# A change to a kernel

A Trainium2 kernel in raw Bass. Each change is traced through the code before it is run; then its result is given, and at the end why.

## The inputs

The reference program's inputs, by name, type and shape:

~~~text
L0_attn_x: float32 [8, 1024, 512]
L0_attn_time_decay: float32 [512]
L0_attn_time_first: float32 [512]
L0_attn_time_mix_k: float32 [1, 1, 512]
L0_attn_time_mix_v: float32 [1, 1, 512]
L0_attn_time_mix_r: float32 [1, 1, 512]
L0_attn_Wk: float32 [512, 512]
L0_attn_Wv: float32 [512, 512]
L0_attn_Wr: float32 [512, 512]
L0_attn_Wo: float32 [512, 512]
L0_ffn_scores: float32 [2048, 8]
L0_ffn_expert_weights: float32 [2048, 2]
L0_ffn_top_experts: int32 [2048, 2]
L0_ffn_w1: float32 [512, 4096]
L0_ffn_w2: float32 [4096, 512]
L0_c: float32 [8, 512]
L0_wmod: float32 [512, 3072]
~~~

## The kernel

This version passes the check below. Parts that the changes do not touch are left out, as marked.

~~~python
from contextlib import ExitStack
import concourse.bass as bass
from concourse import mybir
P = 128
F32 = mybir.dt.float32
F32R = mybir.dt.float32r
ALU = mybir.AluOpType
ACT = mybir.ActivationFunctionType
EPS = 1e-5
LN_EXP_SET = 6
NEG_HUGE = -1e38
GATE_FLOOR = 0.25
B, T, C = 8, 1024, 512
CT = C // P
ST = 512
TT_ = ST // P
STEPS = B * T // ST
NTOK = 2048
FT = 4
FH = 4096
GROUPS = FH // (FT * P)
CHUNKS = NTOK // ST
TOKT = NTOK // P
MK, MV, MR, MO = range(4)
SPLIT = 2
SCALE1, SHIFT1, SCALE2, SHIFT2 = range(4)
def attention(nc, io, per, scratch, out):
    with ExitStack() as ctx:
        def sb(name, shape, dt=F32):
            return ctx.enter_context(nc.sbuf_tensor(name, shape, dt))
        def sem(name):
            return ctx.enter_context(nc.semaphore(name))
        xin = sb("xin", [P, 2, TT_, C])
        xres = sb("xres", [P, TT_, C])
# ... lines 35 to 58 left out
        proj = [ctx.enter_context(nc.psum_tensor(f"proj{m}", [P, 2, ST], F32)) for m in range(3)]
        misc = ctx.enter_context(nc.psum_tensor("misc", [P, 2, ST], F32))
# ... lines 61 to 104 left out
        mod2_rows_ready = sem("mod2_rows_ready")
        mod2_in_psum = sem("mod2_in_psum")
        mod2_ready = sem("mod2_ready")
        wt_in_psum = sem("wt_in_psum")
        wt_hi_ready = sem("wt_hi_ready")
        wt_lo_ready = sem("wt_lo_ready")
        wt_even = sem("wt_even")
        wt_odd = sem("wt_odd")
        x_loaded = [sem("x_loaded0"), sem("x_loaded1")]
        xres_loaded = sem("xres_loaded")
        gate_loaded = sem("gate_loaded")
        out_stored = sem("out_stored")
        mod_ready = sem("mod_ready")
        bn_ready = sem("bn_ready")
        mv_ready = sem("mv_ready")
        lnv_ready = sem("lnv_ready")
        rstd_ready = sem("rstd_ready")
        nmr_ready = sem("nmr_ready")
        xn_ready = sem("xn_ready")
        xnT_in_psum = sem("xnT_in_psum")
        shift_ready = sem("shift_ready")
# ... lines 126 to 155 left out
        logm_ready = sem("logm_ready")
        inv_ready = sem("inv_ready")
        num_ready = sem("num_ready")
        y_ready = sem("y_ready")
        o_in_psum = sem("o_in_psum")
        wo_ready = sem("wo_ready")
        res_ready = sem("res_ready")
        x_rows = io["x"].rearrange("(s t p) c -> s p t c", t=TT_, p=P)
        out_rows = out.rearrange("(s t p) c -> s p t c", t=TT_, p=P)
        block = ctx.enter_context(nc.Block())
        def over_batches(eng, batch):
            batch(0, first=True, last=False)
            with eng.Fori(1, B - 1) as b:
                batch(b, first=False, last=False)
            batch(B - 1, first=False, last=True)
        @block.sync
        def _(sp):
            def load_x(b, h):
                s = b * 2 + h
                sp.dma_start(xin[:, h], x_rows[bass.ds(s, 1)].rearrange("o p t c -> (o p) t c")
                             ).then_inc(x_loaded[h], 16)
            def load_gate(b):
                sp.dma_start(gate[:], scratch["gates"][0, bass.ds(b, 1), :].to_broadcast([P, C])
                             ).then_inc(gate_loaded, 16)
            def residual(step, wait_stored):
                if wait_stored:
                    sp.wait_ge(out_stored, step * 16)
                sp.dma_start(xres[:], x_rows[bass.ds(step, 1)].rearrange("o p t c -> (o p) t c")
                             ).then_inc(xres_loaded, 16)
                sp.wait_ge(res_ready, step * 4 + 4)
                sp.dma_start(out_rows[bass.ds(step, 1)].rearrange("o p t c -> (o p) t c"), xres[:]
                             ).then_inc(out_stored, 16)
            sp.dma_start(c_in, io["c"]).then_inc(c_loaded, 16)
            for i, name in enumerate(("mix_k", "mix_v", "mix_r", "decay", "first")):
                sp.dma_start(chan_rows[i * CT:(i + 1) * CT, :], io[name].rearrange("(c p) -> c p", p=P)
                             ).then_inc(chan_loaded, 16)
            wmod_rows = io["wmod"].rearrange("(k p) n -> p k n", p=P)
            for m, name in enumerate(("Wk", "Wv", "Wr", "Wo")):
                if m == 2:
                    load_x(0, 0)
                    sp.dma_start(wmod1, wmod_rows[:, :, 0:2 * C]).then_inc(wmod1_loaded, 16)
                sp.dma_start(w_raw[m], io[name].rearrange("(t p) c -> p t c", p=P)).then_inc(w_loaded[m], 16)
            load_x(0, 1)
            sp.dma_start(wmod_ga, wmod_rows[:, :, 2 * C:3 * C]).then_inc(wmod_ga_loaded, 16)
# ... lines 200 to 202 left out
            def batch(b, first, left):
                for h in range(2):
                    s = b * 2 + h
                    if first and h == 1:
                        sp.wait_ge(gate_rows_ready, 1)
                        sp.dma_start(scratch["gates"].rearrange("g b c -> b g c"), gate_rows).then_inc(gates_stored, 16)
                        sp.wait_ge(gates_stored, 16)
                        load_gate(b)
                    if not first and h == 0:
                        sp.wait_ge(wo_ready, b * 4)
                        load_gate(b)
                    if left > h:
                        sp.wait_ge(xnT_in_psum, s * 4 + 8)
                        load_x(b + 1 + h, 1 - h)
                    if left == 0 and h == 0:
                        sp.wait_ge(xnT_in_psum, STEPS * 4)
                        sp.dma_start(wmod2.rearrange("p k q c -> p k (q c)"), wmod_rows[:, :, 3 * C:5 * C]
                                     ).then_inc(wmod2_loaded, 16)
                    if not (first and h == 0):
                        residual(s - 1, not first)
            batch(0, True, 2)
            with sp.Fori(1, B - 2) as b:
                batch(b, False, 2)
            batch(B - 2, False, 1)
            batch(B - 1, False, 0)
            step = STEPS - 1
            sp.wait_ge(out_stored, step * 16)
            sp.dma_start(xres[:], x_rows[step]).then_inc(xres_loaded, 16)
            for t in range(TT_):
                sp.wait_ge(res_ready, step * 4 + t + 1)
                sp.dma_start(out_rows[step, :, t], xres[:, t]).then_inc(out_stored, 16)
            sp.wait_ge(out_stored, (step + TT_) * 16)
        @block.gpsimd
        def _(pool):
            pool.memset(per["ident"][:], 0.0).then_inc(ident_zero, 1)
            pool.memset(per["eps"][:], EPS).then_inc(eps_ready, 1)
            pool.wait_ge(ident_zero, 1)
            pool.affine_select(out=per["ident"][:], in_=per["ident"][:], compare_op=ALU.not_equal, fill=1.0, base=0,
                               pattern=[[-1, P]], channel_multiplier=1).then_inc(ident_ready, 1)
        @block.scalar
        def _(act):
            def transposed_weights(m):
                for c in range(0, CT, 1 if m < SPLIT else 2):
                    act.wait_ge(wt_in_psum, 4 * m + c + 1)
                    if m < SPLIT:
                        nc.scalar.activation(per["wT_hi"][:, m, c, :], proj[2][:, c % 2], ACT.Copy
                                             ).then_inc(wt_hi_ready, 1)
                    else:
                        nc.scalar.activation(per["wT"][:, m - SPLIT, c, :], proj[2][:, 0], ACT.Copy
                                             ).then_inc(wt_even, 1)
            def rstd_of(s):
                act.wait_ge(mv_ready, s * 4 + 4)
                nc.scalar.activation(lnv[:], mv[:, :, 1], ACT.Ln, bias=per["eps"][:, 0:1]).then_inc(lnv_ready, 1)
                act.wait_ge(lnv_ready, s + 1)
                nc.scalar.activation(rstd[:], lnv[:], ACT.Exp, scale=-0.5).then_inc(rstd_ready, 1)
            def normalise(s, h):
                act.wait_ge(nmr_ready, s + 1)
                for t in range(TT_):
                    nc.scalar.activation(xin[:, h, t], xin[:, h, t], ACT.Identity, bias=nmr[:, t:t + 1],
                                         scale=rstd[:, t:t + 1]).then_inc(xn_ready, 1)
            def modulate(s, b, cs, first_step):
                act.wait_ge(mod_ready, b + 1)
                act.wait_ge(shift_ready, s + 1)
                if not first_step:
                    act.wait_ge(mixsum_ready, s * 12)
                for c in cs:
                    act.wait_ge(xnT_in_psum, s * 4 + c + 1)
                    nc.scalar.activation(hT[:, c, 1:ST + 1], misc[:, c % 2], ACT.Identity,
                                         bias=mod[:, SHIFT1, c:c + 1], scale=mod[:, SCALE1, c:c + 1]
                                         ).then_inc(hT_ready, 1)
# ... lines 273 to 284 left out
            def mix_leading(s, m, old):
                if old:
                    act.wait_ge(in_psum[m], s * 2)
                for k in range(0, CT, 2):
                    act.wait_ge(mixsum_ready, s * 12 + 4 * m + k + 2)
                    nc.scalar.activation(mix_hi[:, m, k:k + 2], mix[m][:, k:k + 2], ACT.Copy).then_inc(mixhi_ready, 1)
            def evacuate_kv(u, q, m, old):
                act.wait_ge(in_psum[m], u + 1)
                if old and m == 0:
                    act.wait_ge(kp_ready, u)
                if old and m == 1:
                    act.wait_ge(y_ready, u - 1)
                nc.scalar.activation(kb if m == 0 else vb[:, q], proj[m][:], ACT.Copy
                                     ).then_inc(k_ready if m == 0 else v_ready, 1)
            def evacuate_r(u, old):
                act.wait_ge(in_psum[2], u + 1)
                if old:
                    act.wait_ge(logm_ready, u)
                nc.scalar.activation(mb, proj[2][:], ACT.Relu, scale=-1.0).then_inc(m_ready, 1)
                nc.scalar.activation(eb, proj[2][:], ACT.Abs).then_inc(absr_ready, 1)
                act.wait_ge(absr_ready, u + 1)
                nc.scalar.activation(eb, eb, ACT.Exp, scale=-1.0).then_inc(eb_ready, 1)
            def state_weights(u, p):
                act.wait_ge(kp_ready, u + 1)
                for i in range(2):
                    c = 2 * p + i
                    nc.scalar.activation(e1[:, i], kp[:, i], ACT.Relu, bias=per["neg_w"][:, c:c + 1]
                                         ).then_inc(e1_arg, 1)
                    nc.scalar.activation(ha[:, i], kp[:, i], ACT.Relu, bias=per["w"][:, c:c + 1], scale=-1.0
                                         ).then_inc(ha_arg, 1)
                act.wait_ge(e1_arg, u * 2 + 2)
                nc.scalar.activation(e1[:], e1[:], ACT.Exp, scale=-1.0).then_inc(e1_ready, 1)
                act.wait_ge(ha_arg, u * 2 + 2)
                nc.scalar.activation(ha[:], ha[:], ACT.Exp, scale=-1.0).then_inc(ha_ready, 1)
            def output_weights(u, p, old):
                if old:
                    act.wait_ge(y_ready, u)
                for i in range(2):
                    c = 2 * p + i
                    nc.scalar.activation(ga[:, i], kp[:, i], ACT.Relu, bias=per["neg_u"][:, c:c + 1], scale=-1.0
                                         ).then_inc(ga_arg, 1)
                    nc.scalar.activation(gb[:, i], kp[:, i], ACT.Relu, bias=per["chan"][:, 4, c:c + 1]
                                         ).then_inc(gb_arg, 1)
                act.wait_ge(ga_arg, u * 2 + 2)
                nc.scalar.activation(ga[:], ga[:], ACT.Exp, scale=-1.0).then_inc(ga_ready, 1)
                act.wait_ge(gb_arg, u * 2 + 2)
                nc.scalar.activation(gb[:], gb[:], ACT.Exp, scale=-1.0).then_inc(gb_ready, 1)
            def log_den(u):
                act.wait_ge(full_den_ready, u + 1)
                nc.scalar.activation(ga[:], ga[:], ACT.Ln).then_inc(log_ready, 1)
            def inverse(u):
                act.wait_ge(logm_ready, u + 1)
                nc.scalar.activation(ga[:], ga[:], ACT.Exp, scale=-1.0).then_inc(inv_ready, 1)
            act.add_instruction(mybir.InstLoadActFuncSet(name=nc.get_next_instruction_name(),
                                                         act_func_set_id=LN_EXP_SET, ins=[], outs=[]))
            act.wait_ge(cT_in_psum, 1)
            nc.scalar.activation(silu_exp[:], cT_ps, ACT.Exp, scale=-1.0).then_inc(c_exp_ready, 1)
# ... lines 342 to 348 left out
            act.wait_ge(mod_rows_in_psum, 1)
            nc.scalar.activation(mod_rows[:, 0], proj[1][0:B, 0], ACT.Copy).then_inc(mod_rows_ready, 1)
            modulate(0, 0, range(CT), True)
            mixprods(0, 0, range(CT), False)
# ... lines 353 to 364 left out
            def batch(b, first, last):
                for h in range(2):
                    s = b * 2 + h
                    u = b * 4 + 2 * h
                    ahead = not (last and h == 1)
                    nb = b + h
                    behind = not (first and h == 0)
                    if ahead:
                        modulate(s + 1, nb, range(0, 2), False)
                    evacuate_r(u, behind)
                    if ahead:
                        mixprods(s + 1, 0, range(0, 2), True)
                    log_den(u)
                    evacuate_kv(u + 1, 1, 0, True)
                    if ahead:
                        modulate(s + 1, nb, range(2, 4), False)
                    inverse(u)
                    if ahead:
                        mixprods(s + 1, 0, range(2, 4), True)
                    state_weights(u + 1, 1)
                    if ahead:
                        mix_leading(s + 1, 0, True)
                    evacuate_kv(u + 1, 1, 1, behind)
                    if ahead:
                        mixprods(s + 1, 1, range(CT), True)
                    output_weights(u + 1, 1, True)
                    if ahead:
                        mix_leading(s + 1, 1, True)
                    if not last:
                        rstd_of(s + 2)
                    evacuate_r(u + 1, True)
                    if ahead:
                        evacuate_kv(u + 2, 0, 0, True)
                        mixprods(s + 1, 2, range(CT), True)
                    log_den(u + 1)
                    if not last:
                        normalise(s + 2, h)
                    inverse(u + 1)
                    if ahead:
                        state_weights(u + 2, 0)
                        evacuate_kv(u + 2, 0, 1, True)
                        output_weights(u + 2, 0, True)
            over_batches(act, batch)
            for q in range(2):
                act.wait_ge(mod2_rows_in_psum, q + 1)
                nc.scalar.activation(mod2_rows[:, q], proj[0][0:B, q], ACT.Copy).then_inc(mod2_rows_ready, 1)
        @block.tensor
        def _(pe):
            def transposes(s, h, cs, old):
                pe.wait_ge(xn_ready, s * 4 + 4)
                for c in cs:
                    if c >= 2:
                        pe.wait_ge(hT_ready, s * 4 + c - 1)
                    elif old:
                        pe.wait_ge(res_ready, s * 4 - 9 + c)
                    for t in range(TT_):
                        last = nc.tensor.transpose(misc[:, c % 2, t * P:(t + 1) * P], xin[:, h, t, c * P:(c + 1) * P],
                                                   per["ident"][:])
                    last.then_inc(xnT_in_psum, 1)
            def project(s, h, p, u, ms, old):
                for m in ms:
                    if m < SPLIT:
                        pe.wait_ge(mixlo_ready, s * 2 * SPLIT + 2 * m + 2)
                    else:
                        pe.wait_ge(mixsum_ready, s * 12 + 4 * m + 4)
                    if old:
# ... lines 431 to 443 left out
                    last.then_inc(in_psum[m], 1)
            def out_project(s, b, h, ts, ahead):
                pe.wait_ge(wo_ready, b * 4 + 4)
                pe.wait_ge(y_ready, s * 2 + 2)
                for t in ts:
                    if t >= 2:
                        pe.wait_ge(res_ready, s * 4 + t - 1)
                    elif ahead:
                        pe.wait_ge(hT_ready, s * 4 + 8 + t + 3)
                    else:
                        pe.wait_ge(res_ready, s * 4 - 1 + t)
                    for c in range(CT):
                        last = nc.tensor.matmul(misc[:, t % 2], yT[:, h, c, t * P:(t + 1) * P], wo_ga[:, c],
                                                start=(c == 0), stop=(c == CT - 1))
                    last.then_inc(o_in_psum, 1)
            def transpose_weights(m):
                pe.wait_ge(w_loaded[m], 16)
# ... lines 461 to 470 left out
            def modulation(dest, w, col):
                for k in range(CT):
                    last = nc.tensor.matmul(dest, siluT[:, k, :], w[:, k, col * C:(col + 1) * C], start=(k == 0),
                                            stop=(k == CT - 1))
                return last
            def gates():
                pe.wait_ge(hT_ready, 8)
                pe.wait_ge(wmod_ga_loaded, 16)
                modulation(misc[0:B, 0], wmod_ga, 0)
                pe.wait_ge(wmod_gb_loaded, 16)
                modulation(misc[0:B, 1], wmod_gb, 0).then_inc(gates_in_psum, 1)
            pe.wait_ge(ident_ready, 1)
            pe.wait_ge(chan_loaded, 80)
# ... lines 484 to 512 left out
            def batch(b, first, last):
                for h in range(2):
                    s = b * 2 + h
                    u = b * 4 + 2 * h
                    ahead = not (last and h == 1)
                    if ahead:
                        if first:
                            pe.wait_ge(hT_ready, s * 4 + 4)
                        if first and h == 1:
                            pe.wait_ge(gates_taken, 3)
                        transposes(s + 1, 1 - h, range(0, 2), not first)
                    project(s, h, 1, u + 1, range(0, 1), True)
                    if ahead:
                        transposes(s + 1, 1 - h, range(2, 4), not first)
                    project(s, h, 1, u + 1, range(1, 3), True)
                    behind = not (first and h == 0)
                    if behind:
                        out_project(s - 1, b - 1 + h, 1 - h, range(0, 2), ahead)
                    else:
                        gates()
                    if ahead:
                        project(s + 1, 1 - h, 0, u + 2, range(0, 1), True)
                    if behind:
                        out_project(s - 1, b - 1 + h, 1 - h, range(2, 4), ahead)
                    if ahead:
                        project(s + 1, 1 - h, 0, u + 2, range(1, 3), True)
            over_batches(pe, batch)
            pe.wait_ge(wmod2_loaded, 16)
            pe.wait_ge(k_ready, STEPS * 2)
            for q in range(2):
                for k in range(CT):
                    last = nc.tensor.matmul(proj[0][0:B, q], siluT[:, k, :], wmod2[:, k, 1 - q], start=(k == 0),
                                            stop=(k == CT - 1))
                last.then_inc(mod2_rows_in_psum, 1)
            pe.wait_ge(v_ready, STEPS * 2)
            pe.wait_ge(mod2_rows_ready, 2)
            for q in range(2):
# ... lines 550 to 555 left out
        def _(dve):
            def stats(s, h, x_count, ts, old):
                if old:
                    dve.wait_ge(lnv_ready, s)
                dve.wait_ge(x_loaded[h], x_count)
                for t in ts:
                    nc.vector.bn_stats(bn6[:, t], xin[:, h, t]).then_inc(bn_ready, 1)
            def aggregate():
                for t in range(TT_):
                    nc.vector.bn_aggr(mv[:, t], bn6[:, t]).then_inc(mv_ready, 1)
            def neg_mean_rstd(s, old):
                if old:
                    dve.wait_ge(xn_ready, s * 4)
                dve.wait_ge(mv_ready, s * 4 + 4)
                dve.wait_ge(rstd_ready, s + 1)
                nc.vector.scalar_tensor_tensor(out=nmr[:], in0=mv[:, :, 0], scalar=-1.0, in1=rstd[:],
                                               op0=ALU.mult, op1=ALU.mult).then_inc(nmr_ready, 1)
            def shift(s, h, first_step):
                if not first_step:
                    dve.wait_ge(mixsum_ready, s * 12)
                if h == 0:
                    nc.vector.memset(hT[:, :, 0], 0.0).then_inc(shift_ready, 1)
                else:
                    dve.wait_ge(hT_ready, s * 4)
                    nc.vector.tensor_copy(hT[:, :, 0], hT[:, :, ST]).then_inc(shift_ready, 1)
            def batch_mod(b, wait_free):
                if wait_free:
                    dve.wait_ge(hT_ready, b * 8)
                nc.vector.tensor_copy(mod[:], per["modT"][:, bass.ds(b, 1), 0:2, :].rearrange("p o q c -> p (o q) c")
                                      ).then_inc(mod_ready, 1)
            def add_shifted(s, m, cs):
                for c in cs:
                    if m == 0 and c == 0:
                        dve.wait_ge(shift_ready, s + 1)
                    dve.wait_ge(mixprod_ready, s * 12 + 4 * m + c + 1)
                    nc.vector.scalar_tensor_tensor(out=mix[m][:, c], in0=hT[:, c, 0:ST],
                                                   scalar=per["one_less_mix"][:, m, c:c + 1], in1=mix[m][:, c],
                                                   op0=ALU.mult, op1=ALU.add).then_inc(mixsum_ready, 1)
            def mix_rest(s, m, ks):
                for k in ks:
                    dve.wait_ge(mixhi_ready, s * 2 * SPLIT + 2 * m + k // 2 + 1)
                    nc.vector.tensor_tensor(mix_lo[:, m, k:k + 2], mix[m][:, k:k + 2], mix_hi[:, m, k:k + 2],
                                            ALU.subtract).then_inc(mixlo_ready, 1)
            def state_start(u, p, h):
                st = state[:, p]
                if h == 0:
                    nc.vector.memset(st[:, 0, :, 0], NEG_HUGE).then_inc(init_ready, 1)
                    nc.vector.memset(st[:, 1:3, :, 0], 0.0).then_inc(init_ready, 1)
                else:
                    nc.vector.tensor_copy(st[:, 0, :, 0], st[:, 0, :, ST]).then_inc(init_ready, 1)
                    nc.vector.tensor_copy(st[:, 1:3, :, 0], st[:, 1:3, :, ST]).then_inc(init_ready, 1)
            def running_max(u, p):
                st = state[:, p]
                dve.wait_ge(k_ready, u + 1)
                dve.wait_ge(init_ready, u * 2 + 2)
                for i in range(2):
                    c = 2 * p + i
                    nc.vector.tensor_tensor_scan(st[:, 0, i, 1:ST + 1], per["w"][:, c:c + 1].to_broadcast([P, ST]),
                                                 kb[:, i], st[:, 0, i, 0:1], ALU.add, ALU.max
                                                 ).then_inc(max_ready, 1)
                dve.wait_ge(max_ready, u * 2 + 2)
                nc.vector.tensor_tensor(kp[:], kb[:], st[:, 0, :, 0:ST], ALU.subtract).then_inc(kp_ready, 1)
            def denominator_states(u, p):
                st = state[:, p]
                dve.wait_ge(ha_ready, u + 1)
                dve.wait_ge(e1_ready, u + 1)
                for i in range(2):
                    nc.vector.tensor_tensor_scan(st[:, 2, i, 1:ST + 1], e1[:, i], ha[:, i], st[:, 2, i, 0:1],
                                                 ALU.mult, ALU.add).then_inc(den_state, 1)
            def weighted_values(u, q):
                dve.wait_ge(v_ready, u + 1)
                dve.wait_ge(den_state, u * 2 + 2)
                nc.vector.tensor_tensor(ha[:], ha[:], vb[:, q], ALU.mult).then_inc(e2v_ready, 1)
            def numerator_states(u, p):
                st = state[:, p]
                dve.wait_ge(e2v_ready, u + 1)
                for i in range(2):
                    nc.vector.tensor_tensor_scan(st[:, 1, i, 1:ST + 1], e1[:, i], ha[:, i], st[:, 1, i, 0:1],
                                                 ALU.mult, ALU.add).then_inc(num_state, 1)
            def outputs(u, p, q):
                st = state[:, p]
                dve.wait_ge(e2v_ready, u + 1)
                dve.wait_ge(ga_ready, u + 1)
                nc.vector.tensor_tensor(vb[:, q], ga[:], vb[:, q], ALU.mult).then_inc(n2_ready, 1)
                dve.wait_ge(gb_ready, u + 1)
                dve.wait_ge(num_state, u * 2 + 2)
                state_part = gb.rearrange("p (o i) t -> p o i t", o=1).to_broadcast([P, 2, 2, ST])
                nc.vector.tensor_tensor(state_bufs[:], state_part, st[:, 1:3, :, 0:ST], ALU.mult
                                        ).then_inc(state_out, 1)
            def denominator(u):
                dve.wait_ge(state_out, u + 1)
                nc.vector.tensor_tensor(ga[:], ga[:], ha[:], ALU.add).then_inc(den_ready, 1)
            def full_denominator(u, q):
                dve.wait_ge(eb_ready, u + 1)
                dve.wait_ge(den_ready, u + 1)
                nc.vector.scalar_tensor_tensor(out=ga[:], in0=eb, scalar=1.0, in1=ga[:], op0=ALU.add,
                                               op1=ALU.mult).then_inc(full_den_ready, 1)
                dve.wait_ge(n2_ready, u + 1)
                nc.vector.tensor_tensor(vb[:, q], vb[:, q], e1[:], ALU.add).then_inc(num_ready, 1)
            def log_plus_m(u):
                dve.wait_ge(log_ready, u + 1)
                dve.wait_ge(m_ready, u + 1)
                nc.vector.tensor_tensor(ga[:], ga[:], mb, ALU.add).then_inc(logm_ready, 1)
            def output(u, p, q, h, s, wait_free):
                if wait_free:
                    dve.wait_ge(o_in_psum, s * 4 - 4)
                dve.wait_ge(num_ready, u + 1)
                dve.wait_ge(inv_ready, u + 1)
                nc.vector.tensor_tensor(yT[:, h, 2 * p:2 * p + 2], vb[:, q], ga[:], ALU.mult).then_inc(y_ready, 1)
            def gate_projection(b):
                dve.wait_ge(o_in_psum, b * 8)
                dve.wait_ge(gate_loaded, b * 16 + 16)
                for c in range(CT):
                    nc.vector.tensor_tensor(wo_ga[:, c], per["wT"][:, MO - SPLIT, c], gate[:], ALU.mult
                                            ).then_inc(wo_ready, 1)
            def residual(step, ts):
                for t in ts:
                    dve.wait_ge(o_in_psum, step * 4 + t + 1)
                    dve.wait_ge(xres_loaded, step * 16 + 16)
                    nc.vector.tensor_tensor(xres[:, t], misc[:, t % 2], xres[:, t], ALU.add).then_inc(res_ready, 1)
            def transposed_weights(m):
                if m < SPLIT:
                    for c in range(CT):
                        dve.wait_ge(wt_hi_ready, 4 * m + c + 1)
                        nc.vector.tensor_tensor(per["wT_lo"][:, m, c, :], proj[2][:, c % 2], per["wT_hi"][:, m, c, :],
                                                ALU.subtract).then_inc(wt_lo_ready, 1)
                else:
                    for c in range(1, CT, 2):
                        dve.wait_ge(wt_in_psum, 4 * m + c + 1)
                        nc.vector.tensor_copy(per["wT"][:, m - SPLIT, c, :], proj[2][:, 1]).then_inc(wt_odd, 1)
            def modulation_rows(ps, first_row, done):
                for q in range(2):
                    nc.vector.tensor_scalar(per["modT"][:, :, first_row + q, :].rearrange("p b c -> p c b"), ps[:, q],
                                            1.0 - q, None, ALU.add).then_inc(done, 1)
            dve.wait_ge(chan_in_psum, 1)
            nc.vector.tensor_copy(per["chan"][:].rearrange("p i c -> p (i c)"), chan_ps).then_inc(chan_ready, 1)
            dve.wait_ge(c_exp_ready, 1)
            nc.vector.tensor_scalar(silu_den[:], silu_exp[:], 1.0, None, ALU.add).then_inc(silu_step, 1)
            dve.wait_ge(silu_step, 1)
            nc.vector.reciprocal(silu_rec[:], silu_den[:]).then_inc(silu_step, 1)
            dve.wait_ge(silu_step, 2)
            nc.vector.tensor_tensor(siluT[:], cT_ps, silu_rec[:], ALU.mult).then_inc(silu_step, 1)
            dve.wait_ge(chan_ready, 1)
            nc.vector.tensor_scalar(per["one_less_mix"][:], per["chan"][:, 0:3, :], -1.0, 1.0, ALU.mult, ALU.add
                                    ).then_inc(const_ready, 1)
            nc.vector.tensor_scalar(per["neg_u"][:], per["chan"][:, 4, :], -1.0, None, ALU.mult
# ... lines 702 to 731 left out
            def gates():
                dve.wait_ge(gates_in_psum, 1)
                nc.vector.tensor_scalar(gate_rows, misc[0:B], 0.0, 2.0, ALU.is_ge, ALU.mult).then_inc(gates_taken, 1)
                nc.vector.tensor_scalar(gate_abs, misc[0:B], -1.0, None, ALU.mult).then_inc(gates_taken, 1)
                dve.wait_ge(gates_taken, 2)
                nc.vector.scalar_tensor_tensor(out=gate_abs, in0=gate_abs, scalar=GATE_FLOOR, in1=misc[0:B],
                                               op0=ALU.max, op1=ALU.max).then_inc(gates_taken, 1)
                dve.wait_ge(gates_taken, 3)
                nc.vector.scalar_tensor_tensor(out=gate_rows, in0=gate_rows, scalar=1.0, in1=gate_abs,
                                               op0=ALU.subtract, op1=ALU.mult).then_inc(gate_rows_ready, 1)
            def batch(b, first, last):
                for h in range(2):
# ... lines 744 to 755 left out
                    if not last:
                        stats(s + 2, h, b * 16 + 32, range(3, TT_), True)
                    numerator_states(u, 0)
                    outputs(u, 0, 0)
# ... lines 760 to 775 left out
                        aggregate()
                    if ahead:
                        mix_rest(s + 1, 0, (0,))
                    weighted_values(u + 1, 1)
                    if ahead:
                        mix_rest(s + 1, 0, (2,))
                    numerator_states(u + 1, 1)
                    if ahead:
                        add_shifted(s + 1, 1, range(CT))
                    if behind:
                        residual(s - 1, range(0, 2))
                    if ahead:
                        mix_rest(s + 1, 1, (0, 2))
                    if not last:
                        neg_mean_rstd(s + 2, True)
                    outputs(u + 1, 1, 1)
                    if ahead:
                        state_start(u + 2, 0, 1 - h)
                        add_shifted(s + 1, 2, range(0, 1))
                    denominator(u + 1)
                    if ahead:
                        add_shifted(s + 1, 2, range(1, 2))
                    full_denominator(u + 1, 1)
                    if ahead:
                        add_shifted(s + 1, 2, range(2, 4))
                    log_plus_m(u + 1)
                    if ahead:
                        running_max(u + 2, 0)
                    output(u + 1, 1, 1, h, s, not first)
                    if behind:
                        residual(s - 1, range(2, 4))
                    else:
                        gates()
            over_batches(dve, batch)
            dve.wait_ge(mod2_in_psum, 1)
            modulation_rows(mod2_ps, SCALE2, mod2_ready)
            residual(STEPS - 1, range(TT_))
def ffn(nc, io, per, out):
    with ExitStack() as ctx:
        def sb(name, shape, dt=F32):
            return ctx.enter_context(nc.sbuf_tensor(name, shape, dt))
        def sem(name):
            return ctx.enter_context(nc.semaphore(name))
        xT_hi = sb("xT_hi", [P, CT, NTOK], F32R)
        xT_lo = sb("xT_lo", [P, CT, NTOK], F32R)
        w1_hi = sb("w1_hi", [P, 2, CT, FT * P], F32R)
# ... lines 822 to 836 left out
        gate = wraw[:, 0:2]
        x1 = sb("x1", [P, 2, TT_, C])
        up = ctx.enter_context(nc.psum_tensor("up", [P, FT, ST], F32))
        down = ctx.enter_context(nc.psum_tensor("down", [P, TT_, C], F32))
        x_tile_loaded = [sem(f"ffn_x_tile_loaded{t}") for t in range(TT_)]
        x_loaded = [sem(f"ffn_x_loaded{c}") for c in range(CHUNKS)]
        ew_loaded = sem("ew_loaded")
# ... lines 844 to 875 left out
        JOBS = 2 * CHUNKS
        TURNS = GROUPS // 2
        def over_turns(eng, turn):
            turn(0, True, False)
            with eng.Fori(1, TURNS - 1) as it:
                turn(it, False, False)
            turn(TURNS - 1, False, True)
        @block.sync
        def _(sp):
            for t in range(TT_):
                sp.dma_start(y[:, t], rows[:, t]).then_inc(x_tile_loaded[t], 16)
            sp.dma_start(wraw[:], w_rows[0][0]).then_inc(wraw_loaded[0], 16)
            for c in range(1, CHUNKS):
                sp.dma_start(y[:, 4 * c:4 * c + 4], rows[:, 4 * c:4 * c + 4]).then_inc(x_loaded[c], 16)
            sp.wait_ge(wlo_ready[0], 2)
            sp.dma_start(wraw[:], w_rows[1][0]).then_inc(wraw_loaded[1], 16)
            sp.dma_start(ew[:], io["ew"].rearrange("(n p) k -> p n k", p=P)).then_inc(ew_loaded, 16)
            with sp.Fori(1, GROUPS) as g:
                for i in range(2):
                    if i == 0:
                        sp.wait_ge(wlo_ready[1], g * 2)
                    else:
                        sp.wait_ge(wlo_ready[0], g * 2 + 2)
                    sp.dma_start(wraw[:], w_rows[i][bass.ds(g, 1)].rearrange("o p c n -> (o p) c n")
                                 ).then_inc(wraw_loaded[i], 16)
            for c in range(2):
                sp.dma_start(x1[:, c], rows[:, 4 * c:4 * c + 4]).then_inc(x1_loaded[c], 16)
            sp.wait_ge(wlo_ready[1], GROUPS * 2)
            for b in range(2):
                sp.dma_start(gate[:, b], per["gates"][1, b:b + 1, :].to_broadcast([P, C])).then_inc(gates_loaded, 16)
            for n in range(TOKT):
                sp.wait_ge(sum_ready, n + 1)
                sp.dma_start(rows[:, n], y[:, n]).then_inc(final_stored, 16)
                if n == 3 or n == 7:
                    c = n // 4 + 2
                    sp.dma_start(x1[:, c % 2], rows[:, 4 * c:4 * c + 4]).then_inc(x1_loaded[c % 2], 16)
            sp.wait_ge(final_stored, TOKT * 16)
        @block.scalar
        def _(act):
            def split_weights(g, q, i):
                act.wait_ge(wraw_loaded[i], g * 16 + 16)
                for k in range(2):
                    nc.scalar.activation(w_hi[i][:, q, 2 * k:2 * k + 2], wraw[:, 2 * k:2 * k + 2], ACT.Copy
                                         ).then_inc(whi_ready[i], 1)
            def gelu(job, q, raw_used, half_used):
                for f in range(FT):
                    act.wait_ge(h_in_psum, job * 4 + f + 1)
                    if raw_used or f >= 2:
                        act.wait_ge(hlo_ready, job * 4 - 1 + f)
                    nc.scalar.activation(h_raw[:, f % 2], up[:, f], ACT.Gelu_apprx_tanh).then_inc(gelu_ready, 1)
                    act.wait_ge(gelu_ready, job * 4 + f + 1)
                    if f == 0 and half_used:
                        act.wait_ge(y_in_psum, job * 4 - 4)
                    nc.scalar.activation(h_hi[:, q, f], h_raw[:, f % 2], ACT.Copy).then_inc(hhi_ready, 1)
            def chunk_rstd(c):
                ts = slice(4 * c, 4 * c + 4)
                act.wait_ge(mv_ready, 4 * c + 4)
                nc.scalar.activation(lnv[:, ts], mv[:, ts, 1], ACT.Ln, bias=per["eps"][:, 0:1]).then_inc(lnv_ready, 1)
                act.wait_ge(lnv_ready, c + 1)
                nc.scalar.activation(rstd[:, ts], lnv[:, ts], ACT.Exp, scale=-0.5).then_inc(rstd_ready, 1)
            def chunk_normalise(c):
                act.wait_ge(nmr_ready, c + 1)
                for t in range(4 * c, 4 * c + 4):
                    nc.scalar.activation(y[:, t], y[:, t], ACT.Identity, bias=nmr[:, t:t + 1], scale=rstd[:, t:t + 1]
                                         ).then_inc(xn_ready, 1)
# ... lines 941 to 969 left out
            def turn(it, first, last):
                for j in range(JOBS):
                    job = it * JOBS + j
                    if not (last and j == JOBS - 1):
                        gelu(job + 1, (j + 1) % 2, True, not (first and j == 0))
                    if j % CHUNKS in (1, 2) and not (last and j > CHUNKS):
                        g = it * 2 + j // CHUNKS
                        if j % CHUNKS == 1 and not (first and j == 1):
                            act.wait_ge(y_in_psum, g * 16)
                        split_weights(g + 1, (j // CHUNKS + 1) % 2, j % CHUNKS - 1)
            over_turns(act, turn)
        @block.gpsimd
        def _(pool):
            for c in range(CHUNKS):
                pool.wait_ge(xnT_in_psum, 4 * c + 4)
                pool.memset(y[:, 4 * c:4 * c + 4], 0.0).then_inc(zero_ready, 1)
        @block.tensor
        def _(pe):
            def first_product(job, g, q, chunk, fs, prologue, group0):
                pe.wait_ge(wlo_ready[0], g * 2 + 2)
                for f in fs:
                    if not prologue:
                        pe.wait_ge(gelu_ready, job * 4 - 3 + f)
                    ft, ts = slice(f * P, (f + 1) * P), slice(chunk * ST, (chunk + 1) * ST)
                    for c in range(CT):
                        if group0 and f == fs[0]:
                            pe.wait_ge(xlo_ready, 4 * chunk + c + 1)
                        hi, lo = w1_hi[:, q, c, ft], w1_lo[:, q, c, ft]
                        nc.tensor.matmul(up[:, f], hi, xT_hi[:, c, ts], start=(c == 0), stop=False)
                        nc.tensor.matmul(up[:, f], hi, xT_lo[:, c, ts], start=False, stop=False)
                        last = nc.tensor.matmul(up[:, f], lo, xT_hi[:, c, ts], start=False, stop=(c == CT - 1))
                    last.then_inc(h_in_psum, 1)
            def second_product(job, g, q, hq, old):
                pe.wait_ge(hlo_ready, job * 4 + 4)
                pe.wait_ge(wlo_ready[1], g * 2 + 2)
                for t in range(TT_):
                    if old:
                        pe.wait_ge(y_ready, job * 4 - 3 + t)
                    else:
                        pe.wait_ge(xT_ready, 4 * CHUNKS)
                    ts = slice(t * P, (t + 1) * P)
                    for f in range(FT):
                        hi, lo = h_hi[:, hq, f, ts], h_lo[:, hq, f, ts]
                        nc.tensor.matmul(down[:, t], hi, w2_hi[:, q, f], start=(f == 0), stop=False)
                        nc.tensor.matmul(down[:, t], hi, w2_lo[:, q, f], start=False, stop=False)
                        last = nc.tensor.matmul(down[:, t], lo, w2_hi[:, q, f], start=False, stop=(f == FT - 1))
                    last.then_inc(y_in_psum, 1)
            def chunk_transposes(c):
                if c < 2:
                    pe.wait_ge(xn_ready, 4 * c + 4)
                else:
                    pe.wait_ge(xn_late_ready, 4 * c - 4)
                for k in range(CT):
                    if c >= 1:
                        pe.wait_ge(xT_ready, 4 * c - 3 + k)
                    for t in range(TT_):
                        last = nc.tensor.transpose(down[:, k, t * P:(t + 1) * P], y[:, 4 * c + t, k * P:(k + 1) * P],
                                                   per["ident"][:])
                    last.then_inc(xnT_in_psum, 1)
            chunk_transposes(0)
            first_product(0, 0, 0, 0, range(0, 2), True, True)
            chunk_transposes(1)
            first_product(0, 0, 0, 0, range(2, 4), True, True)
            first_product(1, 0, 0, 1, range(0, 1), False, True)
            chunk_transposes(2)
            first_product(1, 0, 0, 1, range(1, 3), False, True)
            chunk_transposes(3)
            first_product(1, 0, 0, 1, range(3, 4), False, True)
            def turn(it, first, last):
                for j in range(JOBS):
                    job = it * JOBS + j
                    n = j + 1
                    if not (first and j == 0 or last and j == JOBS - 1):
                        first_product(job + 1, it * 2 + n // CHUNKS, (n // CHUNKS) % 2, n % CHUNKS, range(FT), False,
                                      first and n < CHUNKS)
                    second_product(job, it * 2 + j // CHUNKS, j // CHUNKS, j % 2, not (first and j == 0))
            over_turns(pe, turn)
        @block.vector
        def _(dve):
            def split_rest(g, q, i):
                for k in range(2):
                    dve.wait_ge(whi_ready[i], g * 2 + k + 1)
                    nc.vector.tensor_tensor(w_lo[i][:, q, 2 * k:2 * k + 2], wraw[:, 2 * k:2 * k + 2],
                                            w_hi[i][:, q, 2 * k:2 * k + 2], ALU.subtract
                                            ).then_inc(wlo_ready[i], 1)
            def h_rest(job, q, half_used):
                for f in range(FT):
                    dve.wait_ge(hhi_ready, job * 4 + f + 1)
                    if f == 0 and half_used:
                        dve.wait_ge(y_in_psum, job * 4 - 4)
                    nc.vector.tensor_tensor(h_lo[:, q, f], h_raw[:, f % 2], h_hi[:, q, f], ALU.subtract
                                            ).then_inc(hlo_ready, 1)
            def accumulate(job, chunk, old):
                for t in range(TT_):
                    n = chunk * TT_ + t
                    dve.wait_ge(y_in_psum, job * 4 + t + 1)
                    if old:
                        dve.wait_ge(y_ready, job * 4 - 4 * CHUNKS + t + 1)
                    nc.vector.tensor_tensor(y[:, n], down[:, t], y[:, n], ALU.add).then_inc(y_ready, 1)
            def chunk_stats(c):
                for t in range(4 * c, 4 * c + 4):
                    dve.wait_ge(x_loaded[c] if c else x_tile_loaded[t], 16)
                    nc.vector.bn_stats(bn6[:, t], y[:, t]).then_inc(bn_ready, 1)
                for t in range(4 * c, 4 * c + 4):
                    dve.wait_ge(bn_ready, t + 1)
                    nc.vector.bn_aggr(mv[:, t], bn6[:, t]).then_inc(mv_ready, 1)
            def chunk_neg_mean_rstd(c):
                ts = slice(4 * c, 4 * c + 4)
                dve.wait_ge(mv_ready, 4 * c + 4)
                dve.wait_ge(rstd_ready, c + 1)
                nc.vector.scalar_tensor_tensor(out=nmr[:, ts], in0=mv[:, ts, 0], scalar=-1.0, in1=rstd[:, ts],
                                               op0=ALU.mult, op1=ALU.mult).then_inc(nmr_ready, 1)
            def chunk_normalise(c):
                dve.wait_ge(nmr_ready, c + 1)
                for t in range(4 * c, 4 * c + 4):
                    nc.vector.tensor_scalar(y[:, t], y[:, t], rstd[:, t:t + 1], nmr[:, t:t + 1], ALU.mult, ALU.add
                                            ).then_inc(xn_late_ready, 1)
            def chunk_rest(c):
                for k in range(CT):
                    dve.wait_ge(xhi_ready, 4 * c + k + 1)
                    cs = slice(c * ST, (c + 1) * ST)
                    nc.vector.tensor_tensor(xT_lo[:, k, cs], h_raw[:, k % 2], xT_hi[:, k, cs], ALU.subtract
                                            ).then_inc(xlo_ready, 1)
# ... lines 1093 to 1109 left out
            dve.wait_ge(ew_loaded, 16)
            nc.vector.tensor_tensor(wsum[:], ew[:, :, 0], ew[:, :, 1], ALU.add).then_inc(wsum_ready, 1)
            dve.wait_ge(zero_ready, CHUNKS)
            def finish(chunk):
# ... lines 1114 to 1136 left out
def adaln_rwkv_ffn(nc, io, out):
    with ExitStack() as ctx:
        def sb(name, shape, dt=F32):
            return ctx.enter_context(nc.sbuf_tensor(name, shape, dt))
        scratch = {"gates": nc.dram_tensor("gates", (2, B, C), F32, kind="Internal").ap()}
# ... lines 1142 to 1153 left out
        with ExitStack() as attention_only:
            for name, count, dt in (("wT", 4 - SPLIT, F32), ("wT_hi", SPLIT, F32R), ("wT_lo", SPLIT, F32R)):
                per[name] = attention_only.enter_context(nc.sbuf_tensor(name, [P, count, CT, C], dt))
            attention(nc, io, per, scratch, out)
        ffn(nc, io, per, out)
_INS = {
# ... lines 1160 to 1164 left out
def kernel(**inputs):
# ... lines 1166 to 1170 left out
    arrays, io = {}, {}
    for name, short in _INS.items():
# ... lines 1173 to 1178 left out
        io[short] = nc.dram_tensor(f"in_{short}", a.shape, _mybir.dt.from_np(a.dtype), kind="ExternalInput").ap()
    out = nc.dram_tensor("out_0", (B * T, C), _mybir.dt.float32, kind="ExternalOutput").ap()
# ... lines 1181 to 1184 left out
~~~

## The check

Each version is built for the chip and then run in the instruction-level simulator with its race detector on. The run must end, and the outputs must be finite and agree with the reference within bounds. A version can fail by a data race, a semaphore race, a deadlock, NaN or inf, wrong values, a read of memory that it has not written, or a refusal by the build. The simulator fills memory that was never written with NaN and refuses most reads of bytes that still belong to an earlier tile.

## Change 1, to the kernel above

~~~diff
--- before.py
+++ after.py
@@ -111,9 +111,9 @@
         wt_even = sem("wt_even")
         wt_odd = sem("wt_odd")
         x_loaded = [sem("x_loaded0"), sem("x_loaded1")]
-        xres_loaded = sem("xres_loaded")
+        x_copied = [sem("x_copied0"), sem("x_copied1")]
         gate_loaded = sem("gate_loaded")
-        out_stored = sem("out_stored")
+        out_stored = [sem("out_stored0"), sem("out_stored1")]
         mod_ready = sem("mod_ready")
         bn_ready = sem("bn_ready")
         mv_ready = sem("mv_ready")
@@ -162,6 +162,8 @@
         res_ready = sem("res_ready")
         x_rows = io["x"].rearrange("(s t p) c -> s p t c", t=TT_, p=P)
         out_rows = out.rearrange("(s t p) c -> s p t c", t=TT_, p=P)
+        x_tokens = io["x"].rearrange("(s n) c -> s n c", n=ST)
+        out_tokens = out.rearrange("(s n) c -> s n c", n=ST)
         block = ctx.enter_context(nc.Block())
         def over_batches(eng, batch):
             batch(0, first=True, last=False)
@@ -177,14 +179,10 @@
             def load_gate(b):
                 sp.dma_start(gate[:], scratch["gates"][0, bass.ds(b, 1), :].to_broadcast([P, C])
                              ).then_inc(gate_loaded, 16)
-            def residual(step, wait_stored):
-                if wait_stored:
-                    sp.wait_ge(out_stored, step * 16)
-                sp.dma_start(xres[:], x_rows[bass.ds(step, 1)].rearrange("o p t c -> (o p) t c")
-                             ).then_inc(xres_loaded, 16)
-                sp.wait_ge(res_ready, step * 4 + 4)
-                sp.dma_start(out_rows[bass.ds(step, 1)].rearrange("o p t c -> (o p) t c"), xres[:]
-                             ).then_inc(out_stored, 16)
+            def residual(step, half, second):
+                if second:
+                    sp.wait_ge(out_stored[1], step * 16 - 16)
+                sp.dma_start(out_tokens[bass.ds(step, 1)], x_tokens[bass.ds(step, 1)]).then_inc(x_copied[half], 16)
             sp.dma_start(c_in, io["c"]).then_inc(c_loaded, 16)
             for i, name in enumerate(("mix_k", "mix_v", "mix_r", "decay", "first")):
                 sp.dma_start(chan_rows[i * CT:(i + 1) * CT, :], io[name].rearrange("(c p) -> c p", p=P)
@@ -219,19 +217,13 @@
                         sp.dma_start(wmod2.rearrange("p k q c -> p k (q c)"), wmod_rows[:, :, 3 * C:5 * C]
                                      ).then_inc(wmod2_loaded, 16)
                     if not (first and h == 0):
-                        residual(s - 1, not first)
+                        residual(s - 1, 1 - h, not first)
             batch(0, True, 2)
             with sp.Fori(1, B - 2) as b:
                 batch(b, False, 2)
             batch(B - 2, False, 1)
             batch(B - 1, False, 0)
-            step = STEPS - 1
-            sp.wait_ge(out_stored, step * 16)
-            sp.dma_start(xres[:], x_rows[step]).then_inc(xres_loaded, 16)
-            for t in range(TT_):
-                sp.wait_ge(res_ready, step * 4 + t + 1)
-                sp.dma_start(out_rows[step, :, t], xres[:, t]).then_inc(out_stored, 16)
-            sp.wait_ge(out_stored, (step + TT_) * 16)
+            residual(STEPS - 1, 1, True)
         @block.gpsimd
         def _(pool):
             pool.memset(per["ident"][:], 0.0).then_inc(ident_zero, 1)
@@ -239,6 +231,23 @@
             pool.wait_ge(ident_zero, 1)
             pool.affine_select(out=per["ident"][:], in_=per["ident"][:], compare_op=ALU.not_equal, fill=1.0, base=0,
                                pattern=[[-1, P]], channel_multiplier=1).then_inc(ident_ready, 1)
+            def add_to_out(step, pair, half):
+                pool.wait_ge(x_copied[half], pair * 16 + 16)
+                for t in range(0, TT_, 2):
+                    pool.wait_ge(res_ready, step * 4 + t + 2)
+                    pool.dma_start(out_rows[bass.ds(step, 1), :, t:t + 2].rearrange("o p t c -> (o p) t c"),
+                                   xres[:, t:t + 2], accum_op=ALU.add).then_inc(out_stored[t // 2], 16)
+            with pool.Fori(0, B - 1) as pair:
+                for half in range(2):
+                    add_to_out(pair * 2 + half, pair, half)
+            add_to_out(STEPS - 2, B - 1, 0)
+            step = STEPS - 1
+            pool.wait_ge(x_copied[1], B * 16)
+            for t in range(TT_):
+                pool.wait_ge(res_ready, step * 4 + t + 1)
+                pool.dma_start(out_rows[step, :, t], xres[:, t], accum_op=ALU.add).then_inc(out_stored[t // 2], 16)
+            for half in range(2):
+                pool.wait_ge(out_stored[half], (step + 2) * 16)
         @block.scalar
         def _(act):
             def transposed_weights(m):
@@ -329,6 +338,12 @@
                 nc.scalar.activation(ga[:], ga[:], ACT.Exp, scale=-1.0).then_inc(ga_ready, 1)
                 act.wait_ge(gb_arg, u * 2 + 2)
                 nc.scalar.activation(gb[:], gb[:], ACT.Exp, scale=-1.0).then_inc(gb_ready, 1)
+            def attended(step, ts):
+                for t in ts:
+                    act.wait_ge(o_in_psum, step * 4 + t + 1)
+                    if t % 2 == 0:
+                        act.wait_ge(out_stored[t // 2], step * 16)
+                    nc.scalar.activation(xres[:, t], misc[:, t % 2], ACT.Copy).then_inc(res_ready, 1)
             def log_den(u):
                 act.wait_ge(full_den_ready, u + 1)
                 nc.scalar.activation(ga[:], ga[:], ACT.Ln).then_inc(log_ready, 1)
@@ -390,6 +405,8 @@
                     output_weights(u + 1, 1, True)
                     if ahead:
                         mix_leading(s + 1, 1, True)
+                    if behind:
+                        attended(s - 1, range(0, 2))
                     if not last:
                         rstd_of(s + 2)
                     evacuate_r(u + 1, True)
@@ -404,10 +421,13 @@
                         state_weights(u + 2, 0)
                         evacuate_kv(u + 2, 0, 1, True)
                         output_weights(u + 2, 0, True)
+                    if behind:
+                        attended(s - 1, range(2, 4))
             over_batches(act, batch)
             for q in range(2):
                 act.wait_ge(mod2_rows_in_psum, q + 1)
                 nc.scalar.activation(mod2_rows[:, q], proj[0][0:B, q], ACT.Copy).then_inc(mod2_rows_ready, 1)
+            attended(STEPS - 1, range(TT_))
         @block.tensor
         def _(pe):
             def transposes(s, h, cs, old):
@@ -668,11 +688,6 @@
                 for c in range(CT):
                     nc.vector.tensor_tensor(wo_ga[:, c], per["wT"][:, MO - SPLIT, c], gate[:], ALU.mult
                                             ).then_inc(wo_ready, 1)
-            def residual(step, ts):
-                for t in ts:
-                    dve.wait_ge(o_in_psum, step * 4 + t + 1)
-                    dve.wait_ge(xres_loaded, step * 16 + 16)
-                    nc.vector.tensor_tensor(xres[:, t], misc[:, t % 2], xres[:, t], ALU.add).then_inc(res_ready, 1)
             def transposed_weights(m):
                 if m < SPLIT:
                     for c in range(CT):
@@ -782,8 +797,6 @@
                     numerator_states(u + 1, 1)
                     if ahead:
                         add_shifted(s + 1, 1, range(CT))
-                    if behind:
-                        residual(s - 1, range(0, 2))
                     if ahead:
                         mix_rest(s + 1, 1, (0, 2))
                     if not last:
@@ -802,14 +815,11 @@
                     if ahead:
                         running_max(u + 2, 0)
                     output(u + 1, 1, 1, h, s, not first)
-                    if behind:
-                        residual(s - 1, range(2, 4))
-                    else:
+                    if not behind:
                         gates()
             over_batches(dve, batch)
             dve.wait_ge(mod2_in_psum, 1)
             modulation_rows(mod2_ps, SCALE2, mod2_ready)
-            residual(STEPS - 1, range(TT_))
 def ffn(nc, io, per, out):
     with ExitStack() as ctx:
         def sb(name, shape, dt=F32):
~~~

### Trace

1. The diff, hunk by hunk.
- Semaphores: `xres_loaded` goes. `x_copied[2]` comes, and `out_stored` becomes a pair.
- Views `x_tokens` and `out_tokens`, shape [16, 512, 512].
- SP `residual`: now a DRAM-to-DRAM copy x to out, incrementing `x_copied[half]`.
- SP calls: half is `1 - h`. The tail is one `residual(STEPS - 1, 1, True)`.
- Pool: `add_to_out` accumulates xres into out, with a Fori over 7 pairs, step 14, step 15 by tile, and a final wait.
- ACT: `attended` copies misc to xres and increments `res_ready`, at two places per half-batch and after the loop.
- DVE: `residual` and its three calls go.

2. Operands. ACT reads fp32 PSUM and writes fp32 SBUF, both legal. Copy is in every activation set by the Trainium skill's ScalarE page, so set 6 stays valid. The accumulating DMA is issued from Pool, the engine the DMA page requires, with fp32 on both sides and no cast. The plain copy is [1,512,512] on both sides and contiguous. Two more semaphores and no new buffer need no space sum.

3. Half and count agreement. SP at s=1 (h=1) copies step 0 into half 0; s=2 copies step 1 into half 1; the tail copies step 15 into half 1. Pool pair 0 waits for 16 on each half, and pair 6 (steps 12, 13) for 112. `add_to_out(STEPS - 2, B - 1, 0)` waits for 128, which is the eight even copies. Step 15 waits `B * 16` = 128, the eight odd copies. These match.

4. Can two copies be in flight on one `x_copied`? The copy of step n waits for `out_stored[1]` at 16(n-1), meaning tiles 2-3 of steps 0..n-2 are added. Pool issued the add of n-2 only after `x_copied` of that half reached its full count. Step 1 waits for 0, step 2 for 16, step 15 for 224. Same-half copies are therefore ordered.

5. Can two adds share `out_stored` ambiguously? For step n, ACT waits for `out_stored[t // 2]` at 16n at t=0 and t=2 before rewriting that pair. Pool issues the add of n after `res_ready` 4n+2 or 4n+4. So the add of n is issued only after that of n-1 has landed. In step 15 two DMAs per half overlap, but the only later wait is (15+2)*16 = 272, the total of 14+1+2 = 17 DMAs. No intermediate value is waited on there.

6. Does the accumulate meet another access of the same out rows? The Trainium skill's DMA page warns that nothing holds the bytes between read and write. The copy of the same step is waited for in full, tiles name disjoint rows, and later copies go to other steps. It closes.

7. xres reuse. ACT writes t=0 and t=1 after the half-0 add of the previous step, and t=2, t=3 after half 1. Pool reads `xres[:, t:t + 2]` only after `res_ready` covers both. Step 0 waits for 0. Could startup scratch such as `gate_rows` overlie xres? Those views are left out. Even so, `attended(0)` follows `o_in_psum`, then `wo_ready` 4, `gate_loaded` 16 and `gates_stored` 16, so the gate traffic has finished first.

8. misc banks with the new reader. Transposing s+1, c=0 waits for `res_ready` 4(s+1)-9 = 4s-5, which is step s-2, t=2, the last read of bank 0. c=1 waits for 4s-4, t=3 of bank 1. `out_project(s-1)` t=0 waits for `hT_ready` 4s+7, modulate c=2 of s+1; t=2 waits for `res_ready` 4(s-1)+1. Every count keeps its meaning, as ACT increments once per tile in t order. Gates at s=0 are covered by `gates_taken` 3 before `transposes(2)`. No bank is left open.

9. Deadlock in a middle iteration s. ACT reaches `attended(s-1, 0:2)` after `mix_leading(s+1, 1)`. It needs PE's first `out_project` part, which follows `project(s, ..., range(1, 3))`. That stage needs mixes from the previous iteration, evacuations already issued and `hT_ready` 4s+7 and 4s+8 from `modulate(s + 1, nb, range(2, 4), False)`, earlier on ACT, plus `y_ready` 2s from the previous DVE iteration and `wo_ready` 4(b+h) from `gate_projection`, whose call site is left out (step 11). PE's second part needs only `res_ready` from `attended(0:2)`. PE then does the last project, which ACT needs for `evacuate_kv(u + 2, 0, 1, True)`, and this stands after `attended(0:2)`. The closing `attended(2:4)` needs PE's second part, already reachable. PE's next `transposes` waits for that end of the ACT iteration, and `modulate(s+2)` comes after it in ACT order. No cycle appears in the printed lines.

10. Cycle through Pool and SP. `attended(s-1)` needs the adds of s-2, which need the copy of s-2, issued in SP iteration s-1 after `xnT_in_psum` 4s+4, from PE iteration s-1. That copy waits for the adds of s-4 and s-3 only. At s=14, SP waits for 64 before copying step 13. PE `transposes(15)` needs `res_ready` 51 and 52, from step 12, whose ACT write needs only the adds of step 11, copied in SP iteration 12. It closes.

11. `gate_projection` has a left-out call site. It waits for `o_in_psum` 8b, including tiles 2-3 of step 2b-1. The printed producers do not need DVE beyond `add_shifted(s+1, 1)`, the same DVE point the removed residual stood behind, so no earlier DVE progress is newly required.

12. Waits lost with DVE `residual`. `output` has its own `o_in_psum` 4s-4 for yT, and `gate_projection` its own. `load_x` is ordered by `xnT_in_psum`, behind `xn_ready` and `nmr_ready`, hence after the DVE statistics. `wmod2` waits for 64, which already implies `res_ready` 52, the value SP had waited for before. Nothing loses its cover.

13. The end. Last iteration, s=15: `out_project(14)` waits for `res_ready` 55 and 56, from step 13. ACT then copies the two mod2 rows, then `attended(15)`. PE order there is partly left out (lines 550 to 555); the printed `mod2_rows_ready` wait comes before them and ACT meets it first. Pool waits for 272 on both halves before leaving the block, so out is complete when ffn reads `rows`, provided the block joins the engines, as the reuse of SBUF between the two phases also requires.

14. Values: out = x + attention in fp32, one addition as before. x is copied before each add, and no tile is added twice (7*2 + 1 + 1 = 16 steps).

15. Weighing: no fault was found. The riskiest new access is the accumulate into out on bytes just copied, closed by `pool.wait_ge(x_copied[half], pair * 16 + 16)`. Next is the xres rewrite, closed by `act.wait_ge(out_stored[t // 2], step * 16)`. Left-out lines and the join at block end hold the remaining doubt. The forecast is a pass.

Verdict before the run: it passes the check (chance of passing: 82 in 100).

### Result

The version passed the check.

## Why change 1 passed

A near version failed with a semaphore race:

~~~text
SemaphoreRace: SP (I-115) increments semaphore 139:x_copied from 16 to 32 and is not ordered after Pool (I-8113)'s wait for it >= 16, which can be met by SP (I-77) (incremented it to 16) and also by this update: on hardware the wait may pass after either.
~~~

From that version to this one:

~~~diff
--- before.py
+++ after.py
@@ -112,5 +112,5 @@
         wt_odd = sem("wt_odd")
         x_loaded = [sem("x_loaded0"), sem("x_loaded1")]
-        x_copied = sem("x_copied")
+        x_copied = [sem("x_copied0"), sem("x_copied1")]
         gate_loaded = sem("gate_loaded")
         out_stored = [sem("out_stored0"), sem("out_stored1")]
@@ -180,6 +180,8 @@
                 sp.dma_start(gate[:], scratch["gates"][0, bass.ds(b, 1), :].to_broadcast([P, C])
                              ).then_inc(gate_loaded, 16)
-            def residual(step):
-                sp.dma_start(out_tokens[bass.ds(step, 1)], x_tokens[bass.ds(step, 1)]).then_inc(x_copied, 16)
+            def residual(step, half, second):
+                if second:
+                    sp.wait_ge(out_stored[1], step * 16 - 16)
+                sp.dma_start(out_tokens[bass.ds(step, 1)], x_tokens[bass.ds(step, 1)]).then_inc(x_copied[half], 16)
             sp.dma_start(c_in, io["c"]).then_inc(c_loaded, 16)
             for i, name in enumerate(("mix_k", "mix_v", "mix_r", "decay", "first")):
@@ -216,5 +218,5 @@
                                      ).then_inc(wmod2_loaded, 16)
                     if not (first and h == 0):
-                        residual(s - 1)
+                        residual(s - 1, 1 - h, not first)
             batch(0, True, 2)
             with sp.Fori(1, B - 2) as b:
@@ -222,5 +224,5 @@
             batch(B - 2, False, 1)
             batch(B - 1, False, 0)
-            residual(STEPS - 1)
+            residual(STEPS - 1, 1, True)
         @block.gpsimd
         def _(pool):
@@ -230,14 +232,16 @@
             pool.affine_select(out=per["ident"][:], in_=per["ident"][:], compare_op=ALU.not_equal, fill=1.0, base=0,
                                pattern=[[-1, P]], channel_multiplier=1).then_inc(ident_ready, 1)
-            def add_to_out(step):
-                pool.wait_ge(x_copied, step * 16 + 16)
+            def add_to_out(step, pair, half):
+                pool.wait_ge(x_copied[half], pair * 16 + 16)
                 for t in range(0, TT_, 2):
                     pool.wait_ge(res_ready, step * 4 + t + 2)
                     pool.dma_start(out_rows[bass.ds(step, 1), :, t:t + 2].rearrange("o p t c -> (o p) t c"),
                                    xres[:, t:t + 2], accum_op=ALU.add).then_inc(out_stored[t // 2], 16)
-            with pool.Fori(0, STEPS - 1) as step:
-                add_to_out(step)
+            with pool.Fori(0, B - 1) as pair:
+                for half in range(2):
+                    add_to_out(pair * 2 + half, pair, half)
+            add_to_out(STEPS - 2, B - 1, 0)
             step = STEPS - 1
-            pool.wait_ge(x_copied, step * 16 + 16)
+            pool.wait_ge(x_copied[1], B * 16)
             for t in range(TT_):
                 pool.wait_ge(res_ready, step * 4 + t + 1)
~~~

The change could most easily break at the point where Pool learns that x has been copied into out, because SP runs ahead and can have the next copy in flight.

In the near version one `x_copied` served every step and `residual` had no wait. Pool's wait for 16 could be met by `SP (I-77)` or by `SP (I-115)`, likely the copies of steps 0 and 1. The checker's rule, taken from the message, is that an increment which can also meet a wait must be ordered after it, or after the increments that the wait counted.

Here neighbouring steps use different semaphores, through `x_copied[half]`. Within one half, `sp.wait_ge(out_stored[1], step * 16 - 16)` orders the copies. Step 2 waits for 16, which is the tiles 2-3 add of step 0. Pool issued that add after its own `pool.wait_ge(x_copied[half], pair * 16 + 16)`. Step 15 waits for 224, the adds of steps 0 to 13.

The DMA page of the Trainium skill gives the chip's reason: two DMAs in flight on one semaphore can fill a count before the earlier one has landed. An accumulate that ran early could lose its write under the plain copy; that is not run.

The `xres` rewrite is held by `act.wait_ge(out_stored[t // 2], step * 16)`.

The trace in hindsight. The forecast was right. Steps 3 and 4 decided it: matching counts per half, and same-half copies ordered through the adds.

Step 10 is false in "waits for the adds of s-4 and s-3 only". The copy of s-2 waits for 16(s-3), the adds of steps 0 to s-4; s-3 is not included, as step 4 had it.

Step 9 is false in "PE's second part needs only `res_ready`". When `ahead`, `project(s + 1, 1 - h, 0, u + 2, range(0, 1), True)` stands before it on PE and waits for `mixlo_ready`. Its `mix_leading(s + 1, 0, True)` is earlier on ACT, so no cycle follows.

Steps 7, 9, 11 and 13 rested partly on left-out lines or on the join at block end. The pass settles those doubts for the check, not for the chip.

To carry over. When a DMA that a consumer waits on can be issued again before that wait has passed, check that the later increment is ordered after the wait, or after the increments that the wait counts. With alternating semaphores, check also what orders two DMAs on the same one.
